# Eight edge tiles of the fast path gathered row by row from the SP queue instead of by the Pool engine's indirect DMAs

A Trainium2 kernel in raw Bass, reviewed for correctness before it was run.

## The reference

~~~python
import numpy as np
import jax
import jax.numpy as jnp
def _softmax(x, axis=-1):
    return jax.nn.softmax(x, axis=axis)
def _gelu(x):
    return jax.nn.gelu(x, approximate=True)
def _silu(x):
    return jax.nn.silu(x)
def _sigmoid(x):
    return jax.nn.sigmoid(x)
def _layernorm(x, axis=-1, eps=1e-05):
    m = jnp.mean(x, axis=axis, keepdims=True)
    v = jnp.var(x, axis=axis, keepdims=True)
    return (x - m) / jnp.sqrt(v + eps)
def _scatter_add(tgt, idx, src, axis=0):
    return tgt.at[idx].add(src)
def _segment_sum(src, seg, n):
    return jax.ops.segment_sum(src, seg, n)
kernel_name = 'mk_gnn_resnorm_d1_gnn_r8_4d5555'
def setup_inputs(seed: int=0):
    np.random.seed(seed)
    _w = jnp.asarray
    def _rec_inputs():
        import jax
        import jax.numpy as jnp
        _gk = jax.random.key(seed)
        x = -0.000202 + 1 * jax.random.normal(jax.random.fold_in(_gk, 1), (12500, 128), jnp.float32)
        src = jax.random.randint(jax.random.fold_in(_gk, 2), (200000,), 0, 12500, jnp.int32)
        dst = jnp.minimum((12500 * jax.random.uniform(jax.random.fold_in(_gk, 3), (200000,)) ** 2.0).astype(jnp.int32), 99999)
        _o = jnp.argsort(dst, stable=True)
        src = src[_o]
        dst = dst[_o]
        edge_type_9 = jax.random.randint(jax.random.fold_in(_gk, 12), (200000,), 0, 9, jnp.int32)
        return (x, src, dst, edge_type_9)
    x, src, dst, edge_type_9 = _rec_inputs()
    def _L0_gnn_setup():
        import jax, jax.numpy as jnp
        import numpy as np
        NUM_EDGE_TYPES = 8
        HIDDEN = 128
        N_NODES = 6250
        N_EDGES = 75000
        def _gru_cell(x, h, W_ih, W_hh, b_ih, b_hh):
            H = h.shape[-1]
            gi = x @ W_ih.T + b_ih
            gh = h @ W_hh.T + b_hh
            i_r, i_z, i_n = (gi[:, :H], gi[:, H:2 * H], gi[:, 2 * H:])
            h_r, h_z, h_n = (gh[:, :H], gh[:, H:2 * H], gh[:, 2 * H:])
            r = jax.nn.sigmoid(i_r + h_r)
            z = jax.nn.sigmoid(i_z + h_z)
            n = jnp.tanh(i_n + r * h_n)
            return (1.0 - z) * n + z * h
        key = jax.random.key(seed)
        ks = jax.random.split(key, 10)
        H = HIDDEN
        h = jax.random.normal(ks[0], (N_NODES, H), dtype=jnp.float32)
        edge_index = jax.random.randint(ks[1], (2, N_EDGES), 0, N_NODES, dtype=jnp.int32)
        edge_type = jax.random.randint(ks[2], (N_EDGES,), 0, NUM_EDGE_TYPES + 1, dtype=jnp.int32)
        s = 1.0 / np.sqrt(H)
        W_msg = jax.random.uniform(ks[3], (H, H), jnp.float32, -s, s)
        b_msg = jax.random.uniform(ks[4], (H,), jnp.float32, -s, s)
        edge_embed = jax.random.normal(ks[5], (NUM_EDGE_TYPES + 1, H), dtype=jnp.float32)
        W_ih = jax.random.uniform(ks[6], (3 * H, H), jnp.float32, -s, s)
        W_hh = jax.random.uniform(ks[7], (3 * H, H), jnp.float32, -s, s)
        b_ih = jax.random.uniform(ks[8], (3 * H,), jnp.float32, -s, s)
        b_hh = jax.random.uniform(ks[9], (3 * H,), jnp.float32, -s, s)
        return {'h': h, 'edge_index': edge_index, 'edge_type': edge_type, 'num_nodes': N_NODES, 'W_msg': W_msg, 'b_msg': b_msg, 'edge_embed': edge_embed, 'W_ih': W_ih, 'W_hh': W_hh, 'b_ih': b_ih, 'b_hh': b_hh}
    _L0_gnn_all = _L0_gnn_setup()
    _L0_gnn_in = {k: v for k, v in _L0_gnn_all.items() if k in ('W_msg', 'b_msg', 'edge_embed', 'W_ih', 'W_hh', 'b_ih', 'b_hh')}
    del _L0_gnn_all
    return {'x': x, 'src': src, 'dst': dst, 'edge_type_9': edge_type_9, 'L0_gnn_W_msg': _L0_gnn_in['W_msg'], 'L0_gnn_b_msg': _L0_gnn_in['b_msg'], 'L0_gnn_edge_embed': _L0_gnn_in['edge_embed'], 'L0_gnn_W_ih': _L0_gnn_in['W_ih'], 'L0_gnn_W_hh': _L0_gnn_in['W_hh'], 'L0_gnn_b_ih': _L0_gnn_in['b_ih'], 'L0_gnn_b_hh': _L0_gnn_in['b_hh']}
def reference(x, src, dst, edge_type_9, L0_gnn_W_msg, L0_gnn_b_msg, L0_gnn_edge_embed, L0_gnn_W_ih, L0_gnn_W_hh, L0_gnn_b_ih, L0_gnn_b_hh):
    import jax
    import jax.numpy as jnp
    def _L0_gnn_ref(h, edge_index, edge_type, num_nodes, W_msg, b_msg, edge_embed, W_ih, W_hh, b_ih, b_hh):
        import jax, jax.numpy as jnp
        import numpy as np
        NUM_EDGE_TYPES = 8
        HIDDEN = 128
        N_NODES = 6250
        N_EDGES = 75000
        def _gru_cell(x, h, W_ih, W_hh, b_ih, b_hh):
            H = h.shape[-1]
            gi = x @ W_ih.T + b_ih
            gh = h @ W_hh.T + b_hh
            i_r, i_z, i_n = (gi[:, :H], gi[:, H:2 * H], gi[:, 2 * H:])
            h_r, h_z, h_n = (gh[:, :H], gh[:, H:2 * H], gh[:, 2 * H:])
            r = jax.nn.sigmoid(i_r + h_r)
            z = jax.nn.sigmoid(i_z + h_z)
            n = jnp.tanh(i_n + r * h_n)
            return (1.0 - z) * n + z * h
        src = edge_index[0]
        dst = edge_index[1]
        src_h = h[src] @ W_msg.T + b_msg
        emb = edge_embed[jnp.clip(edge_type, 0, NUM_EDGE_TYPES)]
        msg = src_h + emb
        messages = jax.ops.segment_sum(msg, dst, num_segments=num_nodes)
        h_new = _gru_cell(messages, h[:num_nodes], W_ih, W_hh, b_ih, b_hh)
        result = jnp.zeros_like(h).at[:num_nodes].set(h_new)
        return result
    edge_index = jnp.stack([src, dst])
    x = _layernorm(x + _L0_gnn_ref(x, edge_index, edge_type_9, 12500, L0_gnn_W_msg, L0_gnn_b_msg, L0_gnn_edge_embed, L0_gnn_W_ih, L0_gnn_W_hh, L0_gnn_b_ih, L0_gnn_b_hh), axis=-1)
    return x
_drawn_inputs = setup_inputs
def setup_inputs(seed=0):
    import zlib
    import numpy as np
    out = dict(_drawn_inputs(seed))
    spreads = {}
    factors = {'L0_gnn_b_ih': 5.821, 'L0_gnn_b_hh': 7.52}
    for name, (base, spread) in spreads.items():
        noise = np.random.default_rng([zlib.crc32(name.encode()), seed]).standard_normal(out[name].shape)
        drawn = base * np.exp(spread * noise) if base else spread * noise
        out[name] = jnp.asarray(drawn.astype(out[name].dtype))
    for name, factor in factors.items():
        out[name] = (out[name] * factor).astype(out[name].dtype)
    return out
~~~

## The kernel before

This version passed the check below.

Parts that the change does not touch are left out, as marked.

~~~python
import math
import concourse.bass as bass
from concourse import mybir
from contextlib import ExitStack
N, H, E, NT = 12500, 128, 200000, 9
P = 128
G = 4
TILES = 1564
ND = 3328
BN = 256
FB = 128
RUN = 16
NQ = ND // FB
CB0 = ND // BN
MOST = 4
HI = 98
HT = NT + 1
HC = HT + HI
TAIL = N - (HI - 1) * P
SPREAD = math.sqrt(E * math.sqrt(ND / N) * (1 - math.sqrt(ND / N)))
T0 = int((E * math.sqrt(ND / N) - 3.5 * SPREAD) // (G * P)) * G
TC = int((E * math.sqrt(ND / N) + 4.5 * SPREAD) // P) + 2
NG = TILES - T0
GROUPS = NG // G
EP = TILES * P
W = 96
NB = 3
RING = 17
OB = 4
KB = 4 * OB
ROUNDS = TILES // RING
GP = 256
R = 4 * BN
NBLK = (N + BN - 1) // BN
ACC = N + 100
DUMP = N
ND2 = 2 * NT
TW = (G - 1) * ND2 + P
BIAS = (32, 64)
EPS = 1e-5
MARGIN = 100.0
PARTS = 49
XU = 4
XB = 3
UNITS = -(-HI // XU)
PRE = UNITS + 2
LEAD = 0
REST = 10
AHEAD = 3
SWITCH = 22
FIRST = 4
STEPS = (3, 4)
READY = 10
SHIFT = 5
TURN_AT = (15, 18, 21, 22)
BY_ACT = 2
SUM_AT = 19
EARLIER = 0.15
XS = 3 * HI * H // 2
BW = HC * FB // 2
SETTLED = (0.02, 0.06, 0.10)
CLEAR = 0.17
# ... lines 63 to 68 left out
ALU = mybir.AluOpType
ACT = mybir.ActivationFunctionType
AX = mybir.AxisListType.X
ET = mybir.EngineType
# ... lines 73 to 101 left out
RUNS = even_blocks()
NODES = [r * RUN + k for r in RUNS for k in range(RUN)]
PLACE = {n: i for i, n in enumerate(NODES)}
DS = [(n, m, k, tiles) for r in RUNS for n, m, tiles in windows_of(r) for k in range(tiles)]
SLOTS_N = len(DS)
J = -(-SLOTS_N // P)
PIECES = [(0, 4), (4, 8), (8, J)]
TURNS = [(a, min(a + 4, J)) for a in range(0, J, 4)]
BANKS = ND // MOST
# ... lines 111 to 119 left out
BANK_LAST = {b: e for e in range(SLOTS_N) for b, _, _, _ in pieces(e)}
# ... lines 121 to 128 left out
TOLD = frozenset(told_slots())
TOLD_BY = [1 + sum(t < e for t in TOLD) for e in range(SLOTS_N)]
# ... lines 131 to 136 left out
STAGES = ("cn", "hh", "su", "rz", "t2", "th", "yt", "bn", "sd", "ln")
SLOTS = (("cn",), ("hh",), ("su", "rz"), ("t2", "th", "zero"), ("yt",), (), ("bn",), ("sd",), ("ln",))
# ... lines 139 to 225 left out
    assert place(known) - margin(known) >= BN * z
    items += [it for a in active for slot in a for it in slot]
    ub += [float(clear - W)] * 3
    lb += [float(BN * y)] + [float(BN * z)] * 2
    a, b, c = range(GROUPS - 3, GROUPS)
    items += [("hh", y, y), ("G", a), ("GA", a), ("end",), ("cn", y, y), ("hh", z, z), ("G", b), ("GA", b),
              ("su", y, y), ("rz", y, y), ("t2", y, y), ("th", y, y), ("G", c), ("GA", c), ("end",), ("cn", z, z),
              ("su", z, z), ("yt", y, y), ("bn", y, y), ("rz", z, z), ("t2", z, z), ("th", z, z),
              ("yt", z, z), ("bn", z, z), ("sd", y, y), ("sd", z, z), ("ln", y, y), ("ln", z, z)]
    return items, lb, ub, late
SECOND = (NBLK - 3, NBLK - 1)
ITEMS, LB, UB, LATE = schedule()
WG = [width(g) for g in range(GROUPS)]
ORDER = [it[2] for it in ITEMS if it[0] == "hh"]
POS = {b: i for i, b in enumerate(ORDER)}
STORES = [BN // RUN if b < CB0 else 2 if b == NBLK - 1 else 1 for b in ORDER]
def stored(i):
    return 16 * sum(STORES[i % 2:i + 1:2])
def updates_before():
    n, start, out = 0, 0, {}
    for it in ITEMS:
        if it[0] in ("G", "end"):
            start = n
        if it[0] in ("cn", "su"):
            out[(it[0], it[1])] = start
        out[it] = n
        if it[0] == "wrap":
            start = n + 2
        n += 1 if it[0] == "GA" or it[0] == "zero" and it[2] + R // BN < NBLK else 2 if it[0] == "wrap" else 0
    return out
BEFORE = updates_before()
def table_of(i, slow):
    return 0 if not slow and ORDER[i] < CB0 else 1
def counted(i, slow):
    return sum(table_of(j, slow) for j in range(i + 1))
def last_count(i, slow):
    return max([j + 1 for j in range(i) if table_of(j, slow)], default=0)
def gnn_kernel(nc, x, xT, xN, srcT, dstT, typT, dstG, dstC, dstS, dstB, rec, srcA, typA, dstE, low, table, masks,
               wmsg, bmsg, embT, wihT, whhT, bih, bhh, out):
    ctx = ExitStack()
    with ctx:
        def sb(name, shape, dt=F32):
            return ctx.enter_context(nc.sbuf_tensor(name, shape, dt))
        def pb(name, shape):
            return ctx.enter_context(nc.psum_tensor(name, shape, F32))
        def sem(name):
            return ctx.enter_context(nc.semaphore(name))
        mem = sb("mem", [P, XS + 2 * (R + W) + 2 * BW])
        xs = mem[:, 0:XS].bitcast(BF16).rearrange("p (h c f) -> p h c f", c=3, h=HI)
        ring = mem[:, XS:XS + 2 * (R + W)].rearrange("p (a n) -> p a n", a=2)
        bw = [mem[:, XS + 2 * (R + W) + k * BW:XS + 2 * (R + W) + (k + 1) * BW] for k in range(2)]
        Bb = [b.bitcast(F16).rearrange("p (h d) -> p h d", h=HC) for b in bw]
        whole = mem[:, 0:2 * ACC].rearrange("p (a n) -> p a n", a=2)
# ... lines 279 to 317 left out
        junk = ohk[:, :, :].rearrange("p k n -> p (k n)")
        chk = junk[0:1, 0:6 * GROUPS].bitcast(F32)
        ohl = sb("ohl", [P, KB, P], BF16)
        head = ohl[:, :, :].rearrange("p k n -> p (k n)").bitcast(F32)
        tab = head[:, 0:4 * J]
        thr, off, end, keys = (tab[:, k * J:(k + 1) * J] for k in range(4))
        cnt1, cnt2, blkI, recP = (head[:, k * J:(k + 1) * J] for k in range(4, 8))
        blkI, recP = blkI.bitcast(I32), recP.bitcast(I32)
        badc = head[:, 8 * J:9 * J + 2]
        sel = sb("sel", [P, NT - 1 + P], BF16)
        added = sb("added", [P, H])
        tohs = sb("tohs", [P, ND2])
        spare = sb("spare", [P, 1])
        mm = sb("mm", [P, 2, 2])
        wms = sb("wms", [P, H])
        embs = sb("embs", [P, ND2])
        bmc = sb("bmc", [P, 1])
        mask = sb("mask", [P, 2])
        wih = sb("wih", [P, 3 * H])
        wihc = sb("wihc", [P, 3 * H])
        whh = sb("whh", [P, 3 * H])
        emw = sb("emw", [P, 4 * H], F32R)
        cnts = sb("cnts", [P, 2, BN], F32R)
        eps = sb("eps", [P, 1])
        xb = sb("xb", [P, 2, BN])
        arena = sb("arena", [P, 8 * BN])
        x1 = arena[:, :].rearrange("p (c n) -> p c n", c=4)
        rz = arena[:, 0:2 * BN].rearrange("p (s n) -> p s n", s=2)
        tn = arena[:, 2 * BN:4 * BN].rearrange("p (a s h) -> p a s h", a=2, s=2)
        y = arena[:, 4 * BN:5 * BN].rearrange("p (s h) -> p s h", s=2)
        spill = sb("spill", [P, BN])
        rows = arena[:, 0:4 * BN].rearrange("p (a g) -> p a g", a=2)
        yos = [t.rearrange("p (s h) -> p s h", s=2) for t in (arena[:, 5 * BN:6 * BN], spill[:, :])]
        den = arena[:, 6 * BN:7 * BN]
        xn = arena[:, 7 * BN:8 * BN].rearrange("p (s h) -> p s h", s=2)
# ... lines 353 to 369 left out
        x_d = nc.dram_tensor("x_split", (N, 3 * H), BF16, kind="Internal").ap()
        g_d = nc.dram_tensor("g_scratch", (2 * GP,), F32, kind="Internal").ap()
        psb = pb("psb", [P, NB, 512])
        psf = pb("psf", [P, 512])
        table_bank = pb("table_bank", [P, 512])
        psg = pb("psg", [P, 512])
        pAB = pb("pAB", [P, 2, 512])
        xbank = [pAB[:, 0, :], pAB[:, 1, :], psf[:, :]]
        numbers_words = table_bank[:, 0:MOST * HC // 2]
        count_up = numbers_words.bitcast(F16)
        pAB1 = psb[:, 0:2, :]
        g2 = psg[:, 0:2 * W].rearrange("p (a w) -> p a w", a=2)
        g2s = psg[:, 0:2 * P].rearrange("p (a w) -> p a w", a=2)
        names = ("s_idx s_gl s_dt s_tl s_lb s_w s_io s_id s_d s_mg s_sg s_bg s_fl s_tab s_dc s_so "
                 "s_blk s_ptr s_z s_bad s_sum s_prm s_tm s_te s_cp s_si s_st "
                 "s_bi s_em s_cn s_used s_oh s_acc s_ok s_kd s_eb s_fd s_toh s_tr s_sl s_main "
                 "s_e18 s_wp s_wc s_xn s_hh s_pm s_rz s_t2 s_n s_y s_mv s_sd s_ln s_xc s_p1 s_xe s_p2 s_xl s_xw s_nid s_sc s_tt s_xt s_tv").split()
        S = {n: sem(n) for n in names}
        s_g = [sem(f"s_g{i}") for i in range(RING)]
        s_o = [sem(f"s_o{i}") for i in range(2)]
        s_x = [sem(f"s_x{i}") for i in range(2)]
        s_xd = [sem(f"s_xd{i}") for i in range(4)]
        s_fine = [sem(f"s_fine{i}") for i in range(len(PIECES))]
        s_rec = [sem(f"s_rec{i}") for i in range(len(PIECES))]
        def xg32(slot):
            return xg[:, slot, 0:2 * H].bitcast(F32)
        def onehots(g):
            w = WG[g]
            f = ohs[:, g % AHEAD, 0:G * w]
            halves = f.bitcast(BF16).rearrange("p (g w k) -> p g w k", g=G, k=2)
            return f.rearrange("p (g w) -> p g w", g=G), halves[:, :, :, 1]
        def second(i, slow):
# ... lines 402 to 420 left out
        def store(sp, i):
            b = ORDER[i]
            n0 = b * BN
            yo = yos[i % 2]
            sp.wait_ge(S["s_ln"], i + 1)
            if b < CB0:
                for k in range(BN // RUN):
# ... lines 428 to 436 left out
        def _(sp):
            sp.dma_start(coarseI, dstC.partition_broadcast(P)).then_inc(S["s_dc"], 16)
            def load_x(u):
                if u >= 4:
                    sp.wait_ge(S["s_p1"], u - 3)
                h0, h1 = unit(u)
                full = min(h1, HI - 1)
# ... lines 444 to 449 left out
            load_x(1)
            sp.dma_start(gI[:, :, :], dstG).then_inc(S["s_gl"], 16)
            load_x(2)
            load_x(3)
            sp.dma_start(typI, typT).then_inc(S["s_tl"], 16)
            sp.dma_start(sortI, dstS).then_inc(S["s_so"], 16)
            sp.dma_start(dstI, dstT).then_inc(S["s_dt"], 16)
            sp.dma_start(lbF, low).then_inc(S["s_lb"], 16)
            for u in range(4, UNITS):
                load_x(u)
            sp.wait_ge(S["s_fl"], 1)
            bad = read_flag(ET.SP)
            def split_out(u):
                h0, h1 = unit(u)
                full = min(h1, HI - 1)
                sp.wait_ge(S["s_xl"], u + 1)
                sp.dma_start(x_d[h0 * P:full * P, :].rearrange("(h p) f -> p h f", p=P),
                             xs[:, h0:full, :, :].rearrange("p h c f -> p h (c f)")).then_inc(S["s_xw"], 16)
                if full < h1:
                    sp.dma_start(x_d[full * P:N, :],
                                 xs[0:TAIL, full, :, :].rearrange("p c f -> p (c f)")).then_inc(S["s_xw"], 16)
            def finish(slow):
                sp.wait_ge(S["s_xl"], UNITS)
                for i, b in enumerate(ORDER):
                    if i > 1:
                        sp.wait_ge(S["s_hh"], i - 1)
                    sp.dma_start(xb[:, i % 2, :], xT[:, b * BN:(b + 1) * BN]).then_inc(s_x[i % 2], 16)
                    if second(i, slow):
                        if gone(i, slow):
                            sp.wait_ge(S["s_y"], gone(i, slow))
                        else:
                            sp.wait_ge(S["s_fd"], NQ)
                        sp.dma_start(xn1[:, :, :], xN[b]).then_inc(S["s_xt"], 16)
                    else:
                        if i:
                            sp.wait_ge(S["s_y"], gone(i, slow))
                        sp.dma_start(xn[:, :, :], xN[b]).then_inc(S["s_xn"], 16)
                    if 1 < i < NBLK - 2:
                        store(sp, i - 2)
                for i in range(NBLK - 4, NBLK):
                    store(sp, i)
                for i in (NBLK - 2, NBLK - 1):
                    sp.wait_ge(s_o[i % 2], stored(i))
            with sp.If(bad == 0):
                for u in range(UNITS):
                    split_out(u)
                finish(False)
            with sp.Else():
                finish(True)
        @block.gpsimd
        def _(pool):
            pool.iota(iota[:, :], [[1, MOST * HC]], base=0, channel_multiplier=0,
                      allow_small_or_imprecise_dtypes=True).then_inc(S["s_io"], 1)
            pool.memset(ident[:, :], 0.0).then_inc(S["s_id"], 1)
            pool.wait_ge(S["s_id"], 1)
            pool.affine_select(out=ident[:, :], in_=ident[:, :], compare_op=ALU.not_equal, fill=1.0,
                               base=0, pattern=[[-1, P]], channel_multiplier=1).then_inc(S["s_id"], 1)
            pool.memset(ring[:, :, :], 0.0).then_inc(S["s_z"], 1)
            pool.memset(tohb[:, :, :], 0.0).then_inc(S["s_z"], 1)
            pool.memset(cnts[:, :, :].bitcast(F32), 0.0).then_inc(S["s_z"], 1)
            pool.memset(sel[:, :], 0.0).then_inc(S["s_z"], 1)
            pool.wait_ge(S["s_z"], 4)
            ones = [sel[:, NT - 1:NT], sel[:, ND2 - 1:ND2]] + [cnts[p:p + 1, :, :].bitcast(F32) for p in BIAS]
            for k, t in enumerate(ones):
                pool.memset(t, 1.0).then_inc(S["s_z"], 1)
                pool.wait_ge(S["s_z"], 5 + k)
            pool.wait_ge(S["s_idx"], 16)
            def gather(p, split, idx=idx):
                if p >= RING:
                    pool.wait_ge(S["s_used"], p - RING + 1)
                pool.indirect_dma_start(
                    out=xg[:, p % RING, :] if split else xg32(p % RING), out_offset=None, in_=x_d if split else x,
                    in_offset=bass.IndirectOffsetOnAxis(ap=idx[:, p:p + 1], axis=0),
                ).then_inc(s_g[p % RING], 16)
            for p in range(FIRST):
                gather(p, False)
            for k, (j0, j1) in enumerate(PIECES):
                pool.wait_ge(S["s_blk"], k + 1)
                for j in range(j0, j1):
                    pool.indirect_dma_start(out=fineI[:, j, :], out_offset=None, in_=dstB,
                                            in_offset=bass.IndirectOffsetOnAxis(ap=blkI[:, j:j + 1], axis=0)
                                            ).then_inc(s_fine[k], 16)
            for k, (j0, j1) in enumerate(PIECES):
                pool.wait_ge(S["s_ptr"], k + 1)
                for j in range(j0, j1):
                    pool.indirect_dma_start(out=recI[:, j, :, :].rearrange("p e c -> p (e c)"), out_offset=None,
                                            in_=rec, in_offset=bass.IndirectOffsetOnAxis(ap=recP[:, j:j + 1], axis=1)
                                            ).then_inc(s_rec[k], 16)
            for p in range(FIRST, SWITCH * G):
                gather(p, False)
            pool.wait_ge(S["s_fl"], 1)
            bad = read_flag(ET.Pool)
            with pool.If(bad == 0):
                pool.wait_ge(S["s_xw"], 16 * (UNITS + 1))
                for p in range(SWITCH * G, NG):
                    gather(p, True)
            with pool.Else():
                pool.wait_ge(S["s_si"], 16)
                for p in range(SWITCH * G, TILES):
                    gather(p, False, slow_idx)
        @block.vector
        def _(v):
            cnt = [0]
            def link(ins):
                cnt[0] += 1
                ins.then_inc(S["s_d"], 1)
                v.wait_ge(S["s_d"], cnt[0])
            def more(ins):
                cnt[0] += 1
                ins.then_inc(S["s_d"], 1)
            def settle():
                v.wait_ge(S["s_d"], cnt[0])
            v.wait_ge(S["s_id"], 2)
            v.tensor_scalar(pid[:, :], ident[:, :], 1.0, None, ALU.mult)
            v.tensor_scalar(nid[:, :], ident[:, :], -1.0, None, ALU.mult).then_inc(S["s_nid"], 1)
            more(v.memset(one[:, :], 1.0))
            more(v.memset(eps[:, :], EPS))
# ... lines 567 to 608 left out
            v.tensor_reduce(mm[:, 0, :], gI, AX, ALU.min)
            v.tensor_reduce(mm[:, 1, :], gI, AX, ALU.max).then_inc(S["s_mg"], 1)
            pointers(1)
            v.wait_ge(S["s_tl"], 16)
# ... lines 613 to 649 left out
            v.wait_ge(S["s_em"], 16 * 2)
            v.tensor_scalar(embs[:, :], embs[:, :], bmc[:, 0:1], None, ALU.add).then_inc(S["s_e18"], 1)
            v.wait_ge(s_rec[2], 16 * (PIECES[2][1] - PIECES[2][0]))
            v.tensor_tensor(badc[:, 0:J], recI[:, :, P - 1, 1], end, ALU.is_lt).then_inc(S["s_bad"], 1)
# ... lines 654 to 656 left out
            link(v.tensor_reduce(vi[:, 4:5], vi[:, 0:4], AX, ALU.add))
            v.tensor_scalar(flag[:, :], vi[:, 4:5], 100.0, None, ALU.min).then_inc(S["s_fl"], 1)
            for a in range(BY_ACT, len(TURNS)):
                j0, j1 = TURNS[a]
                cols, n = slice(j0 * P, j1 * P), (j1 - j0) * P
                for c in range(3):
                    i = 3 * a + c
                    v.wait_ge(S["s_tm"], i + 1)
                    if c < 2:
                        v.tensor_copy(prm[:, c, cols, :], psb[:, i % NB, 0:n].unsqueeze(2).to_broadcast([P, n, 2])
                                      ).then_inc(S["s_tv"], 1)
                    else:
                        v.tensor_copy(sort[:, cols], psb[:, i % NB, 0:n]).then_inc(S["s_tv"], 1)
            v.wait_ge(S["s_z"], 8)
            v.wait_ge(S["s_fl"], 1)
            bad = read_flag(ET.DVE)
            def weights():
                v.wait_ge(S["s_wp"], 1)
                v.wait_ge(S["s_bi"], 16 * 2)
                v.wait_ge(S["s_w"], 16 * 4)
# ... lines 677 to 687 left out
                v.scalar_tensor_tensor(out=emw[:, :], in0=emw[:, :].bitcast(F32), scalar=mask[:, 0:1], in1=rest,
                                       op0=ALU.mult, op1=ALU.add).then_inc(S["s_wc"], 1)
            def final(kind, i, b, slow, seen):
                n0 = b * BN
                if kind == "cn":
                    if not table_of(i, slow):
                        return
                    if last_count(i, slow):
                        v.wait_ge(S["s_pm"], last_count(i, slow))
                    if not slow:
                        v.wait_ge(S["s_acc"], seen)
# ... lines 699 to 748 left out
            with v.If(bad == 0):
# ... lines 750 to 792 left out
                def consume(it):
# ... lines 794 to 810 left out
                    elif it[0] == "S":
# ... lines 812 to 815 left out
                        v.tensor_reduce(added[:, :], psf[:, 0:3 * H].rearrange("p (c f) -> p f c", c=3), AX, ALU.add
                                        ).then_inc(S["s_sc"], 1)
                    elif it[0] == "weights":
                        weights()
# ... lines 820 to 835 left out
            with v.Else():
                cnt[0] = linked
                settle()
                for done in ("s_p1", "s_p2", "s_xe", "s_xl"):
                    v.wait_ge(S[done], UNITS)
                v.wait_ge(S["s_prm"], len(PIECES))
                v.wait_ge(S["s_te"], 3 * BY_ACT)
                v.wait_ge(S["s_tv"], 3 * (len(TURNS) - BY_ACT))
                link(v.memset(mem[:, 0:2 * ACC], 0.0))
                v.wait_ge(S["s_st"], 16)
# ... lines 846 to 871 left out
        def _(pe):
            def split(t):
                if t < UNITS:
                    h0, h1 = unit(t)
                    m = (h1 - h0) * H
                    pe.wait_ge(s_xd[t % 4], 16 * (t // 4 + 1) + (16 if h1 == HI else 0))
                    if t >= XB:
                        pe.wait_ge(S["s_xl"], t - XB + 1)
                    pe.matmul(xbank[t % XB][:, 0:m], ident[:, :], x1[:, t % 4, 0:m], start=True, stop=True,
                              skip_group_check=True)
                    pe.wait_ge(S["s_xc"], t + 1)
                    pe.matmul(xbank[t % XB][:, 0:m], nid[:, :], xs[:, h0:h1, 0, :], start=False,
                              stop=True, skip_group_check=True).then_inc(S["s_p1"], 1)
                if 1 <= t <= UNITS:
                    h0, h1 = unit(t - 1)
                    m = (h1 - h0) * H
                    pe.wait_ge(S["s_xe"], t)
                    pe.matmul(xbank[(t - 1) % XB][:, 0:m], nid[:, :], xs[:, h0:h1, 1, :], start=False,
                              stop=True, skip_group_check=True).then_inc(S["s_p2"], 1)
            pe.wait_ge(S["s_id"], 2)
            pe.wait_ge(S["s_nid"], 1)
            def turn(a):
                j0, j1 = TURNS[a]
                pe.wait_ge(S["s_prm"], min(a, len(PIECES) - 1) + 1)
                for c in range(3):
                    i = 3 * a + c
                    if i >= NB + 3 * BY_ACT:
                        pe.wait_ge(S["s_tv"], i - NB - 3 * BY_ACT + 1)
                    elif i >= NB:
                        pe.wait_ge(S["s_te"], i - NB + 1)
                    for j in range(j0, j1):
                        ins = pe.matmul(psb[:, i % NB, (j - j0) * P:(j - j0 + 1) * P], pre[:, c, j, :], pid[:, :],
                                        start=True, stop=True, skip_group_check=True)
                    ins.then_inc(S["s_tm"], 1)
            for t in range(PRE):
                split(t)
                if t in TURN_AT:
                    turn(TURN_AT.index(t))
                if t == SUM_AT:
                    pe.wait_ge(S["s_bad"], 1)
                    pe.matmul(psg[0:1, 2 * P:2 * P + J + 2], one[:, :], badc, start=True, stop=True,
                              skip_group_check=True).then_inc(S["s_sum"], 1)
            pe.wait_ge(S["s_fl"], 1)
            bad = read_flag(ET.PE)
            def weights():
                pe.wait_ge(S["s_w"], 16 * 4)
                pe.wait_ge(S["s_e18"], 1)
                pe.wait_ge(S["s_xl"], UNITS)
                pe.matmul(pAB[:, 0, 0:3 * H], wms[:, :], wih[:, :], start=True, stop=True, skip_group_check=True)
                pe.matmul(pAB[0:ND2, 1, 0:3 * H], embs[:, :], wih[:, :], start=True, stop=True,
                          skip_group_check=True).then_inc(S["s_wp"], 1)
            def final(kind, i, b, slow, seen):
                pAB = buffers(i, slow)[0]
                if kind == "hh":
                    if second(i, slow) and not gone(i, slow):
                        pe.wait_ge(S["s_eb"], BANKS)
                    elif i:
                        pe.wait_ge(S["s_t2"], gone(i, slow))
                    else:
                        pe.wait_ge(S["s_wc"], 1)
                    pe.wait_ge(s_x[i % 2], 16 * (i // 2 + 1))
                    for s in range(2):
                        ins = pe.matmul(pAB[:, s, H:4 * H], xb[:, i % 2, s * P:(s + 1) * P], whh[:, :], start=True, stop=False,
                                        skip_group_check=True)
                    ins.then_inc(S["s_hh"], 1)
                elif kind == "su":
                    if slow:
# ... lines 939 to 949 left out
                    for s in range(2):
                        ins = pe.matmul(pAB[:, s, :], cnts[:, table_of(i, slow), s * P:(s + 1) * P], emw[:, :],
                                        start=False, stop=True, skip_group_check=True)
                    ins.then_inc(S["s_pm"], 1)
            with pe.If(bad == 0):
                pe.wait_ge(S["s_id"], 2)
                for it in ITEMS:
                    if it[0] == "G":
                        g = it[1]
                        w = WG[g]
                        oh, oh16 = onehots(g)
                        pe.wait_ge(S["s_oh"], g + 1)
                        if g:
                            pe.wait_ge(S["s_acc"], BEFORE[("GA", g - 1)] + 1)
                        for j in range(G):
                            p = g * G + j
                            pe.wait_ge(s_g[p % RING], 16 * (p // RING + 1))
                            if g < SWITCH:
                                ins = pe.matmul(g2[:, 0, 0:w], xg32(p % RING), oh[:, j, :], start=(j == 0),
                                                stop=(j == G - 1), skip_group_check=True)
                            else:
                                for c in range(3):
                                    ins = pe.matmul(g2[:, 0, 0:w], xg[:, p % RING, c * H:(c + 1) * H], oh16[:, j, :],
                                                    start=(j == 0 and c == 0), stop=(j == G - 1 and c == 2),
                                                    skip_group_check=True)
                        for j in range(G):
                            ins = pe.matmul(g2[:, 1, 0:w], tohb[:, g % AHEAD, j * ND2:j * ND2 + P], oh16[:, j, :], start=False,
                                            stop=(j == G - 1), skip_group_check=True)
                        ins.then_inc(S["s_used"], G)
                    elif it[0] == "B":
                        e = it[1]
                        _, _, k, tiles = DS[e]
                        if e == 0:
                            pe.wait_ge(S["s_te"], 3 * BY_ACT)
                            pe.wait_ge(S["s_tv"], 3 * (len(TURNS) - BY_ACT))
                        if e % OB == 0:
                            pe.wait_ge(S["s_ok"], e // OB + 1)
                        for bank, held, d, m in pieces(e):
# ... lines 988 to 992 left out
                        if e in TOLD:
                            ins.then_inc(S["s_kd"], 1)
                    elif it[0] == "F":
                        _, q, f = it
                        if f == 0:
                            pe.wait_ge(S["s_eb"], (q + 1) * FB // MOST)
                            if q == 0:
                                pe.wait_ge(S["s_xl"], UNITS)
                            else:
                                pe.wait_ge(S["s_cp"], q)
# ... lines 1003 to 1007 left out
                        if f == PARTS - 1:
                            for t in range(NT):
                                ins = pe.matmul(psf[:, 3 * H:3 * H + FB], sel[:, NT - 1 - t:NT - 1 - t + P], Bb[q % 2][:, t, :], start=False,
                                                stop=(t == NT - 1), skip_group_check=True)
                            ins.then_inc(S["s_fd"], 1)
                    elif it[0] == "T":
                        q = it[1]
                        pe.wait_ge(S["s_sc"], q + 1)
                        pe.matmul(psf[:, 0:FB], added[:, :], ident[:, :], start=True, stop=True, skip_group_check=True
                                  ).then_inc(S["s_tt"], 1)
                    elif it[0] == "weights":
                        weights()
                    elif it[0] in STAGES:
                        final(*it, False, BEFORE[(it[0], it[1])] if it[0] == "su" else 0)
            with pe.Else():
                pe.wait_ge(S["s_id"], 2)
                pe.drain().then_inc(S["s_tr"], 1)
                with pe.Fori(0, ROUNDS) as i:
                    for s in range(RING):
                        t = i * RING + s
                        pe.wait_ge(s_g[s], (i + 1) * 16)
                        pe.wait_ge(S["s_toh"], t + 1)
                        pe.wait_ge(S["s_sl"], t + 1)
                        pe.transpose(g2s[:, 0, :], xg32(s), ident[:, :]).then_inc(S["s_used"], 1)
                        pe.transpose(g2s[0:ND2, 1, :], tohs[:, :], ident[:, :]).then_inc(S["s_tr"], 1)
                weights()
# ... lines 1034 to 1037 left out
        def _(act):
            act.dma_start(idx[:, :], srcT).then_inc(S["s_idx"], 16)
            act.dma_start(tab, table).then_inc(S["s_tab"], 16)
            act.dma_start(embs[:, :], embT).then_inc(S["s_em"], 16)
            act.dma_start(bmc[:, :], bmsg).then_inc(S["s_em"], 16)
            act.dma_start(wms[:, :], wmsg).then_inc(S["s_w"], 16)
            act.dma_start(wih[:, :], wihT).then_inc(S["s_w"], 16)
            act.dma_start(whh[:, :], whhT).then_inc(S["s_w"], 16)
            act.dma_start(mask[:, :], masks).then_inc(S["s_w"], 16)
            def split(t):
                if t < UNITS:
                    h0, h1 = unit(t)
                    act.wait_ge(s_xd[t % 4], 16 * (t // 4 + 1) + (16 if h1 == HI else 0))
                    act.copy(xs[:, h0:h1, 0, :], x1[:, t % 4, 0:(h1 - h0) * H].rearrange("p (h f) -> p h f", f=H)
                             ).then_inc(S["s_xc"], 1)
                for back, c, done, ready in ((1, 1, "s_xe", "s_p1"), (2, 2, "s_xl", "s_p2")):
                    if back <= t < UNITS + back:
                        h0, h1 = unit(t - back)
                        act.wait_ge(S[ready], t - back + 1)
                        act.copy(xs[:, h0:h1, c, :], xbank[(t - back) % XB][:, 0:(h1 - h0) * H]
                                 .rearrange("p (h f) -> p h f", f=H)).then_inc(S[done], 1)
            def turned(a):
                j0, j1 = TURNS[a]
                cols, n = slice(j0 * P, j1 * P), (j1 - j0) * P
# ... lines 1062 to 1083 left out
            def final(kind, i, slow):
                pAB, rz, tn, _, _ = buffers(i, slow)
                _, mv, sd, _ = stats(i, slow)
                if kind == "rz":
                    act.wait_ge(S["s_pm"], i + 1)
                    if gone(i, slow):
                        act.wait_ge(S["s_y"], gone(i, slow))
                    act.activation(rz[:, :, :], pAB[:, :, H:3 * H], ACT.Sigmoid).then_inc(S["s_rz"], 1)
                elif kind == "th":
                    act.wait_ge(S["s_t2"], i + 1)
                    act.activation(tn[:, 1, :, :], tn[:, 1, :, :], ACT.Tanh).then_inc(S["s_n"], 1)
                elif kind == "sd":
                    act.wait_ge(S["s_mv"], i + 1)
                    if gone(i, slow):
                        act.wait_ge(S["s_ln"], gone(i, slow))
                    act.activation(sd[:, :], mv[:, :, 1], ACT.Sqrt, bias=eps[:, 0:1]).then_inc(S["s_sd"], 1)
            with act.If(bad == 0):
                for it in ITEMS:
# ... lines 1102 to 1113 left out
                    elif it[0] == "C":
                        q = it[1]
                        o = q % 2 * FB
                        act.wait_ge(S["s_tt"], q + 1)
                        if q >= 2:
                            act.wait_ge(S["s_pm"], POS[q // 2 - 1] + 1)
                        act.copy(cnts[0:ND2, 0, o:o + FB], psf[0:ND2, 3 * H:3 * H + FB])
                        act.copy(den[:, o:o + FB], psf[:, 0:FB]).then_inc(S["s_cp"], 1)
                    elif it[0] in STAGES:
                        final(it[0], it[1], False)
            with act.Else():
                act.wait_ge(S["s_prm"], len(PIECES))
                act.dma_start(slow_idx, srcA).then_inc(S["s_si"], 16)
                act.dma_start(slow_tI, typA).then_inc(S["s_st"], 16)
                for i, b in enumerate(ORDER):
                    for s in STAGES:
                        final(s, i, True)
def kernel(x, src, dst, edge_type_9, L0_gnn_W_msg, L0_gnn_b_msg, L0_gnn_edge_embed, L0_gnn_W_ih,
# ... lines 1132 to 1135 left out
    cut = T0 * P
    def lay(a):
        return np.ascontiguousarray(a)
    def turned(a, fill):
        a = np.asarray(a)
        return np.concatenate([a[cut:], np.full(EP - E, fill, a.dtype), a[:cut]])
# ... lines 1142 to 1147 left out
    padded = repeated(dst, EP + 1)
    records = np.stack([repeated(src, EP), repeated(dst, EP), repeated(typ, EP)], axis=1)
    placed = np.zeros((NBLK * BN, H), np.float32)
    placed[:N] = x[NODES + list(range(ND, N))]
    order = [2, 0, 1]
    def gates(a, n):
        return np.asarray(a).reshape(3, H, -1)[n].reshape(3 * H, -1).T
    def bias(a, first, blank):
        return lay(np.insert(np.asarray(a).reshape(3, H)[first], blank, 0.0, axis=0).reshape(4 * H))
    def rows(a, fill, part):
        return lay(turned(a, fill)[part].reshape(-1, P).T)
    arrays = {
        "x": lay(x),
        "xT": lay(placed.T),
        "xN": lay(placed.reshape(NBLK, 2, P, H).transpose(0, 2, 1, 3).reshape(NBLK, P, 2, H)),
        "srcT": rows(src, 0, sparse),
        "dstT": rows(dst, -1, sparse),
        "typT": rows(typ, 0, sparse),
        "dstG": repeated(dst[cut:], GP * G * P).reshape(P, 2, G * P),
        "dstC": lay(dst[:TC * P:P]),
        "dstS": lay(np.lib.stride_tricks.sliding_window_view(padded, TILES + 1)[::TILES]),
        "dstB": lay(padded[:TC * P].reshape(TC, P)),
        "rec": lay(records.reshape(TILES, 3 * P)),
        "srcA": by_tile(src, 0),
        "typA": by_tile(typ, 0),
        "dstE": turned(dst, DUMP).reshape(1, EP),
        "low": np.array([LB + UB + [float(w) for w in WG]], np.float32),
        "table": np.array(slot_table(), np.float32),
        "masks": np.array([[float(p < NT or p == BIAS[0]), float(NT <= p < ND2 or p == BIAS[1])] for p in range(P)],
                          np.float32),
        "wmsg": lay(np.asarray(L0_gnn_W_msg)),
# ... lines 1179 to 1186 left out
    args = [nc.dram_tensor(f"in_{k}", a.shape, mybir.dt.from_np(a.dtype), kind="ExternalInput").ap()
            for k, a in arrays.items()]
    out = nc.dram_tensor("out_0", (N, H), F32, kind="ExternalOutput").ap()
# ... lines 1190 to 1193 left out
~~~

## The change

The Pool engine's indirect gathers set the pace of the fast path, so eight of the 764 sparse tiles are taken off it. SP reads their source indices from a small table `srcR` into registers and issues one plain DMA per row from `x_d` into a two-slot buffer `rowx`, in small batches between its usual loads and stores. The buffers lie over `wms` and `wih`, which are free once the weights are combined. The remaining tiles are renumbered densely through `BY_POOL` and `PLACE_OF`, so the gather ring stays full.

~~~diff
--- before.py
+++ after.py
@@ -16,8 +16,11 @@
 HI = 98
 HT = NT + 1
 HC = HT + HI
 TAIL = N - (HI - 1) * P
+BY_ROW = 8
+FINALS = 5
+PER = 9
 SPREAD = math.sqrt(E * math.sqrt(ND / N) * (1 - math.sqrt(ND / N)))
 T0 = int((E * math.sqrt(ND / N) - 3.5 * SPREAD) // (G * P)) * G
 TC = int((E * math.sqrt(ND / N) + 4.5 * SPREAD) // P) + 2
 NG = TILES - T0
@@ -237,8 +240,20 @@
 ITEMS, LB, UB, LATE = schedule()
 WG = [width(g) for g in range(GROUPS)]
 ORDER = [it[2] for it in ITEMS if it[0] == "hh"]
 POS = {b: i for i, b in enumerate(ORDER)}
+def row_groups():
+    out = []
+    for j in range(BY_ROW):
+        last = ORDER[2 + FINALS * (j + 1) - 1]
+        at = next(k for k, it in enumerate(ITEMS) if it[0] == "ln" and it[1] == POS[last])
+        out.append(1 + next(it[1] for it in ITEMS[at:] if it[0] == "G"))
+    return out
+ROW_G = row_groups()
+ROW_OF = {g * G + G - 1: j for j, g in enumerate(ROW_G)}
+BY_POOL = [p for p in range(NG) if p not in ROW_OF]
+PLACE_OF = {p: n for n, p in enumerate(BY_POOL)}
+assert min(ROW_G) >= SWITCH and max(ROW_G) < GROUPS - 3 and 3 * FINALS * PER >= P
 STORES = [BN // RUN if b < CB0 else 2 if b == NBLK - 1 else 1 for b in ORDER]
 def stored(i):
     return 16 * sum(STORES[i % 2:i + 1:2])
 def updates_before():
@@ -259,9 +274,9 @@
 def counted(i, slow):
     return sum(table_of(j, slow) for j in range(i + 1))
 def last_count(i, slow):
     return max([j + 1 for j in range(i) if table_of(j, slow)], default=0)
-def gnn_kernel(nc, x, xT, xN, srcT, dstT, typT, dstG, dstC, dstS, dstB, rec, srcA, typA, dstE, low, table, masks,
+def gnn_kernel(nc, x, xT, xN, srcR, srcT, dstT, typT, dstG, dstC, dstS, dstB, rec, srcA, typA, dstE, low, table, masks,
                wmsg, bmsg, embT, wihT, whhT, bih, bhh, out):
     ctx = ExitStack()
     with ctx:
         def sb(name, shape, dt=F32):
@@ -329,12 +344,14 @@
         tohs = sb("tohs", [P, ND2])
         spare = sb("spare", [P, 1])
         mm = sb("mm", [P, 2, 2])
         wms = sb("wms", [P, H])
+        row_i = wms[0:1, :].bitcast(I32)
         embs = sb("embs", [P, ND2])
         bmc = sb("bmc", [P, 1])
         mask = sb("mask", [P, 2])
         wih = sb("wih", [P, 3 * H])
+        rowx = wih[:, :].bitcast(BF16).rearrange("p (k c) -> p k c", k=2)
         wihc = sb("wihc", [P, 3 * H])
         whh = sb("whh", [P, 3 * H])
         emw = sb("emw", [P, 4 * H], F32R)
         cnts = sb("cnts", [P, 2, BN], F32R)
@@ -382,9 +399,9 @@
         g2s = psg[:, 0:2 * P].rearrange("p (a w) -> p a w", a=2)
         names = ("s_idx s_gl s_dt s_tl s_lb s_w s_io s_id s_d s_mg s_sg s_bg s_fl s_tab s_dc s_so "
                  "s_blk s_ptr s_z s_bad s_sum s_prm s_tm s_te s_cp s_si s_st "
                  "s_bi s_em s_cn s_used s_oh s_acc s_ok s_kd s_eb s_fd s_toh s_tr s_sl s_main "
-                 "s_e18 s_wp s_wc s_xn s_hh s_pm s_rz s_t2 s_n s_y s_mv s_sd s_ln s_xc s_p1 s_xe s_p2 s_xl s_xw s_nid s_sc s_tt s_xt s_tv").split()
+                 "s_e18 s_wp s_wc s_xn s_hh s_pm s_rz s_t2 s_n s_y s_mv s_sd s_ln s_xc s_p1 s_xe s_p2 s_xl s_xw s_nid s_sc s_tt s_xt s_tv s_ri s_row").split()
         S = {n: sem(n) for n in names}
         s_g = [sem(f"s_g{i}") for i in range(RING)]
         s_o = [sem(f"s_o{i}") for i in range(2)]
         s_x = [sem(f"s_x{i}") for i in range(2)]
@@ -467,14 +484,35 @@
                              xs[:, h0:full, :, :].rearrange("p h c f -> p h (c f)")).then_inc(S["s_xw"], 16)
                 if full < h1:
                     sp.dma_start(x_d[full * P:N, :],
                                  xs[0:TAIL, full, :, :].rearrange("p c f -> p (c f)")).then_inc(S["s_xw"], 16)
+            sent, nodes = [0], {}
+            def by_row(count):
+                for n in range(sent[0], min(sent[0] + count, BY_ROW * P)):
+                    j, r = divmod(n, P)
+                    if n == 0:
+                        sp.wait_ge(S["s_wc"], 1)
+                        sp.wait_ge(S["s_xw"], 16 * (UNITS + 1))
+                    if r == 0:
+                        if j >= 2:
+                            sp.wait_ge(S["s_used"], G * (ROW_G[j - 2] + 1))
+                        sp.dma_start(row_i, srcR[j:j + 1, :]).then_inc(S["s_ri"], 16)
+                        sp.wait_ge(S["s_ri"], 16 * (j + 1))
+                    if r % 4 == 0:
+                        _, vals = nc.values_load_multi_w_load_instructions(
+                            row_i[0:1, r:r + 4], engines=[ET.SP], min_val=0, max_val=N - 1,
+                            skip_runtime_bounds_check_because="a source is a node")
+                        nodes.update(enumerate(vals))
+                    sp.dma_start(rowx[r:r + 1, j % 2, :], x_d[bass.ds(nodes[r % 4], 1), :]).then_inc(S["s_row"], 16)
+                    sent[0] = n + 1
             def finish(slow):
                 sp.wait_ge(S["s_xl"], UNITS)
                 for i, b in enumerate(ORDER):
                     if i > 1:
                         sp.wait_ge(S["s_hh"], i - 1)
                     sp.dma_start(xb[:, i % 2, :], xT[:, b * BN:(b + 1) * BN]).then_inc(s_x[i % 2], 16)
+                    if not slow and i >= 2:
+                        by_row(PER)
                     if second(i, slow):
                         if gone(i, slow):
                             sp.wait_ge(S["s_y"], gone(i, slow))
                         else:
@@ -483,10 +521,14 @@
                     else:
                         if i:
                             sp.wait_ge(S["s_y"], gone(i, slow))
                         sp.dma_start(xn[:, :, :], xN[b]).then_inc(S["s_xn"], 16)
+                    if not slow and i >= 2:
+                        by_row(PER)
                     if 1 < i < NBLK - 2:
                         store(sp, i - 2)
+                    if not slow and i >= 2:
+                        by_row(PER)
                 for i in range(NBLK - 4, NBLK):
                     store(sp, i)
                 for i in (NBLK - 2, NBLK - 1):
                     sp.wait_ge(s_o[i % 2], stored(i))
@@ -513,15 +555,16 @@
             for k, t in enumerate(ones):
                 pool.memset(t, 1.0).then_inc(S["s_z"], 1)
                 pool.wait_ge(S["s_z"], 5 + k)
             pool.wait_ge(S["s_idx"], 16)
-            def gather(p, split, idx=idx):
-                if p >= RING:
-                    pool.wait_ge(S["s_used"], p - RING + 1)
+            def gather(p, split, idx=idx, n=None):
+                n = p if n is None else n
+                if n >= RING:
+                    pool.wait_ge(S["s_used"], (BY_POOL[n - RING] if split else n - RING) + 1)
                 pool.indirect_dma_start(
-                    out=xg[:, p % RING, :] if split else xg32(p % RING), out_offset=None, in_=x_d if split else x,
+                    out=xg[:, n % RING, :] if split else xg32(n % RING), out_offset=None, in_=x_d if split else x,
                     in_offset=bass.IndirectOffsetOnAxis(ap=idx[:, p:p + 1], axis=0),
-                ).then_inc(s_g[p % RING], 16)
+                ).then_inc(s_g[n % RING], 16)
             for p in range(FIRST):
                 gather(p, False)
             for k, (j0, j1) in enumerate(PIECES):
                 pool.wait_ge(S["s_blk"], k + 1)
@@ -540,10 +583,10 @@
             pool.wait_ge(S["s_fl"], 1)
             bad = read_flag(ET.Pool)
             with pool.If(bad == 0):
                 pool.wait_ge(S["s_xw"], 16 * (UNITS + 1))
-                for p in range(SWITCH * G, NG):
-                    gather(p, True)
+                for n in range(SWITCH * G, len(BY_POOL)):
+                    gather(BY_POOL[n], True, n=n)
             with pool.Else():
                 pool.wait_ge(S["s_si"], 16)
                 for p in range(SWITCH * G, TILES):
                     gather(p, False, slow_idx)
@@ -962,15 +1005,21 @@
                         if g:
                             pe.wait_ge(S["s_acc"], BEFORE[("GA", g - 1)] + 1)
                         for j in range(G):
                             p = g * G + j
-                            pe.wait_ge(s_g[p % RING], 16 * (p // RING + 1))
+                            if p in ROW_OF:
+                                pe.wait_ge(S["s_row"], 16 * P * (ROW_OF[p] + 1))
+                                parts = rowx[:, ROW_OF[p] % 2, :]
+                            else:
+                                n = PLACE_OF[p]
+                                pe.wait_ge(s_g[n % RING], 16 * (n // RING + 1))
+                                parts = xg[:, n % RING, :]
                             if g < SWITCH:
                                 ins = pe.matmul(g2[:, 0, 0:w], xg32(p % RING), oh[:, j, :], start=(j == 0),
                                                 stop=(j == G - 1), skip_group_check=True)
                             else:
                                 for c in range(3):
-                                    ins = pe.matmul(g2[:, 0, 0:w], xg[:, p % RING, c * H:(c + 1) * H], oh16[:, j, :],
+                                    ins = pe.matmul(g2[:, 0, 0:w], parts[:, c * H:(c + 1) * H], oh16[:, j, :],
                                                     start=(j == 0 and c == 0), stop=(j == G - 1 and c == 2),
                                                     skip_group_check=True)
                         for j in range(G):
                             ins = pe.matmul(g2[:, 1, 0:w], tohb[:, g % AHEAD, j * ND2:j * ND2 + P], oh16[:, j, :], start=False,
@@ -1159,8 +1208,9 @@
     arrays = {
         "x": lay(x),
         "xT": lay(placed.T),
         "xN": lay(placed.reshape(NBLK, 2, P, H).transpose(0, 2, 1, 3).reshape(NBLK, P, 2, H)),
+        "srcR": lay(np.stack([turned(src, 0)[p * P:(p + 1) * P] for p in sorted(ROW_OF)])),
         "srcT": rows(src, 0, sparse),
         "dstT": rows(dst, -1, sparse),
         "typT": rows(typ, 0, sparse),
         "dstG": repeated(dst[cut:], GP * G * P).reshape(P, 2, G * P),
~~~

## The check

The check is the build for the chip, then a run in the instruction-level simulator with its race detector on. The run must end, and the outputs must be finite and agree with the reference within bounds. The ways it can end:

A. it passes
B. a data race: two accesses to the same memory (SBUF, PSUM or DRAM) that nothing orders, a PSUM bank conflict among them
C. a semaphore race: a wait that different increments can meet, or an increment or clear that is not ordered with a wait and can change what the wait sees
D. deadlock or hang: instructions wait on each other for ever, whether the build finds the cycle, the simulator stops, or the run times out
E. NaN or inf turns up in an output or on the way
F. wrong values: finite, but they differ from the reference by more than the check allows
G. a read of memory that was never written or still holds another tile's data, or an access out of bounds
H. the build refuses the kernel: no space, an operand or instruction that the hardware rules do not allow, or a check of the builder such as low-precision accumulation
I. the chip stops the program with an error

## The review, before the run

**Renumbered ring.** `T0` is 800, `NG` 764 and `GROUPS` 191. Pool fills slot `n % RING`, and PE waits `s_g[n % RING]` for `16 * (n // RING + 1)` with `n = PLACE_OF[p]`, so the two agree. Reuse waits `s_used >= BY_POOL[n - RING] + 1`. PE adds `G` per group, so that value is reached only after the group holding that tile. `min(ROW_G) >= SWITCH` keeps `n == p` in the unsplit part. The slow path still has `n = p`. Safe.

**Data and layout.** `wih` as BF16 is 768 columns, which makes two slots of 384, the width of an `x_d` row. `srcR` takes `turned(src, 0)[p*P:(p+1)*P]`, so row r lands on partition r, as `idx[:, p]` does. The dictionary order matches the new signature. Safe.

**Borrowed `wms` and `wih`.** They are read by the two matmuls in PE `weights()`, which raise `s_wp`. DVE waits for that and later raises `s_wc`, and SP waits `s_wc >= 1` before its first row. `x_d` is complete at `16 * (UNITS + 1)`, which is 26 DMAs. The shown code has no later reader. Safe as far as shown.

**`row_i`.** Each load is followed by `sp.wait_ge(S["s_ri"], 16 * (j + 1))`. SP's own register loads precede the next overwrite in program order. Safe.

**Slot reuse of `rowx`.** Tile j waits `s_used >= G * (ROW_G[j - 2] + 1)`, so the PE reads of tile j-2 are finished. Safe.

**Deadlock.** From i = 2, SP sends 27 rows per block. Tile 0's last row, n = 127, goes out at i = 6 after `store(sp, 4)`, which needs only `s_ln >= 5`. PE waits for it after `ln` of position 6. Tile 7 needs row 1023, which falls at i = 39, before `ln` of 41. In the other direction, tile 2 starts at i = 11 and needs the group after `ln` of 6. Tile 7 starts at i = 35 and needs the group after `ln` of 31. About four blocks of slack exceed the pipeline's likely depth. No cycle found.

**Build.** 256 loads of four registers on SP depend on register reuse. The count on `s_row` reaches 16 * 128 * 8 = 16384, far above any other semaphore here. Neither looks plainly illegal.

**`s_row`, the least trusted place.** All 1024 row DMAs do `.then_inc(S["s_row"], 16)`, and PE waits `16 * P * (ROW_OF[p] + 1)`. The first wait is for 2048 and is meant to cover tile 0's 128 rows.

Tile 1 has no `s_used` gate, because that starts at `j >= 2`. Its rows begin with n = 128 in the last batch of i = 6, which sends 126 to 134. So seven tile-1 rows go out in the same batch as the last tile-0 rows, and more follow at i = 7. SP never waits on `s_row`. The `s_ri` wait between the tiles waits for the index load and counts no increment of `s_row`.

Nothing therefore orders tile 1's increments after PE's wait for 2048. For example, 121 finished rows of tile 0 plus seven of tile 1 also give 2048. The same holds later. Tile 2 waits only for PE's use of tile 0, while tile 1's wait for 4096 may still be pending. Only the last wait, 16384, has no later increment to confuse it.

Sharing a queue does not help. The Trainium skill's "DMA: Bandwidth & Descriptors" says completion is not FIFO per issuing engine, and that a semaphore shared by DMAs in flight can reach its count before the earlier transfer has landed. The rest of the kernel avoids this shape: `s_fine` and `s_rec` have one semaphore per piece, `s_g` one per ring slot, and `s_x` alternates with a gate on `s_hh`.

In simulated time tile 0 should land long before PE asks for it, so the numbers would likely be right. The exposure is to the race detector, as an ambiguous wait, or as a data race on `rowx` if it reports memory first.

A 0.19, B 0.08, C 0.58, D 0.04, E 0.01, F 0.02, G 0.01, H 0.06, I 0.01

Forecast: C

## The result

The version failed with a semaphore race.

~~~text
SemaphoreRace: PE (I-28943) waits for semaphore $166 s_row >= 2048, which can be met by SP (I-187) (incremented it to 16), SP (I-192) (incremented it to 32), SP (I-197) (incremented it to 48), SP (I-202) (incremented it to 64), SP (I-216) (incremented it to 80), SP (I-221) (incremented it to 96), SP (I-226) (incremented it to 112), SP (I-231) (incremented it to 128), SP (I-245) (incremented it to 144), SP (I-252) (incremented it to 160), SP (I-257) (incremented it to 176), SP (I-262) (incremented it to 192), SP (I-276) (incremented it to 208), SP (I-281) (incremented it to 224), SP (I-286) (incremented it to 240), SP (I-291) (incremented it to 256), SP (I-305) (incremented it to 272), SP (I-310) (incremented it to 288), SP (I-317) (incremented it to 304), SP (I-322) (incremented it to 320), SP (I-336) (incremented it to 336), SP (I-341) (incremented it to 352), SP (I-346) (incremented it to 368), SP (I-351) (incremented it to 384), SP (I-365) (incremented it to 400), SP (I-370) (incremented it to 416), SP (I-375) (incremented it to 432), SP (I-382) (incremented it to 448), SP (I-396) (incremented it to 464), SP (I-401) (incremented it to 480), SP (I-406) (incremented it to 496), SP (I-411) (incremented it to 512), SP (I-425) (incremented it to 528), SP (I-430) (incremented it to  [cut]
~~~

## The repair

A later version passed the same check. Against the failing version:

~~~diff
--- before.py
+++ after.py
@@ -394,21 +394,22 @@
         xbank = [pAB[:, 0, :], pAB[:, 1, :], psf[:, :]]
         numbers_words = table_bank[:, 0:MOST * HC // 2]
         count_up = numbers_words.bitcast(F16)
         pAB1 = psb[:, 0:2, :]
         g2 = psg[:, 0:2 * W].rearrange("p (a w) -> p a w", a=2)
         g2s = psg[:, 0:2 * P].rearrange("p (a w) -> p a w", a=2)
         names = ("s_idx s_gl s_dt s_tl s_lb s_w s_io s_id s_d s_mg s_sg s_bg s_fl s_tab s_dc s_so "
                  "s_blk s_ptr s_z s_bad s_sum s_prm s_tm s_te s_cp s_si s_st "
                  "s_bi s_em s_cn s_used s_oh s_acc s_ok s_kd s_eb s_fd s_toh s_tr s_sl s_main "
-                 "s_e18 s_wp s_wc s_xn s_hh s_pm s_rz s_t2 s_n s_y s_mv s_sd s_ln s_xc s_p1 s_xe s_p2 s_xl s_xw s_nid s_sc s_tt s_xt s_tv s_ri s_row").split()
+                 "s_e18 s_wp s_wc s_xn s_hh s_pm s_rz s_t2 s_n s_y s_mv s_sd s_ln s_xc s_p1 s_xe s_p2 s_xl s_xw s_nid s_sc s_tt s_xt s_tv s_ri").split()
         S = {n: sem(n) for n in names}
         s_g = [sem(f"s_g{i}") for i in range(RING)]
+        s_row = [sem(f"s_row{i}") for i in range(2)]
         s_o = [sem(f"s_o{i}") for i in range(2)]
         s_x = [sem(f"s_x{i}") for i in range(2)]
         s_xd = [sem(f"s_xd{i}") for i in range(4)]
         s_fine = [sem(f"s_fine{i}") for i in range(len(PIECES))]
         s_rec = [sem(f"s_rec{i}") for i in range(len(PIECES))]
         def xg32(slot):
             return xg[:, slot, 0:2 * H].bitcast(F32)
         def onehots(g):
             w = WG[g]
@@ -496,19 +497,19 @@
                         if j >= 2:
                             sp.wait_ge(S["s_used"], G * (ROW_G[j - 2] + 1))
                         sp.dma_start(row_i, srcR[j:j + 1, :]).then_inc(S["s_ri"], 16)
                         sp.wait_ge(S["s_ri"], 16 * (j + 1))
                     if r % 4 == 0:
                         _, vals = nc.values_load_multi_w_load_instructions(
                             row_i[0:1, r:r + 4], engines=[ET.SP], min_val=0, max_val=N - 1,
                             skip_runtime_bounds_check_because="a source is a node")
                         nodes.update(enumerate(vals))
-                    sp.dma_start(rowx[r:r + 1, j % 2, :], x_d[bass.ds(nodes[r % 4], 1), :]).then_inc(S["s_row"], 16)
+                    sp.dma_start(rowx[r:r + 1, j % 2, :], x_d[bass.ds(nodes[r % 4], 1), :]).then_inc(s_row[j % 2], 16)
                     sent[0] = n + 1
             def finish(slow):
                 sp.wait_ge(S["s_xl"], UNITS)
                 for i, b in enumerate(ORDER):
                     if i > 1:
                         sp.wait_ge(S["s_hh"], i - 1)
                     sp.dma_start(xb[:, i % 2, :], xT[:, b * BN:(b + 1) * BN]).then_inc(s_x[i % 2], 16)
                     if not slow and i >= 2:
                         by_row(PER)
@@ -1001,19 +1002,19 @@
                         g = it[1]
                         w = WG[g]
                         oh, oh16 = onehots(g)
                         pe.wait_ge(S["s_oh"], g + 1)
                         if g:
                             pe.wait_ge(S["s_acc"], BEFORE[("GA", g - 1)] + 1)
                         for j in range(G):
                             p = g * G + j
                             if p in ROW_OF:
-                                pe.wait_ge(S["s_row"], 16 * P * (ROW_OF[p] + 1))
+                                pe.wait_ge(s_row[ROW_OF[p] % 2], 16 * P * (ROW_OF[p] // 2 + 1))
                                 parts = rowx[:, ROW_OF[p] % 2, :]
                             else:
                                 n = PLACE_OF[p]
                                 pe.wait_ge(s_g[n % RING], 16 * (n // RING + 1))
                                 parts = xg[:, n % RING, :]
                             if g < SWITCH:
                                 ins = pe.matmul(g2[:, 0, 0:w], xg32(p % RING), oh[:, j, :], start=(j == 0),
                                                 stop=(j == G - 1), skip_group_check=True)
                             else:
~~~

## Why

**The fault.** All 1024 row DMAs raise one semaphore: `sp.dma_start(rowx[r:r + 1, j % 2, :], ...).then_inc(S["s_row"], 16)`. PE tells the tiles apart only by the running total: `pe.wait_ge(S["s_row"], 16 * P * (ROW_OF[p] + 1))`. For tile 0 that is 16 * 128 = 2048, the value in the tool's message.

A running total shows that tile 0 has landed only if no later tile's increment can arrive until all of tile 0's have arrived or PE has passed that wait. To the race detector, nothing ensures either. The gate written for the row tiles is `if j >= 2: sp.wait_ge(S["s_used"], G * (ROW_G[j - 2] + 1))`. It keeps tile j out of the slot of tile j-2, but it does not hold tile 1 back until PE has taken tile 0.

**The count.** SP sends 3 * `PER` = 27 rows per block from i = 2. Block i = 6 sends rows 108 to 134, and its last batch sends 126 to 134. Rows 126 and 127 finish tile 0; rows 128 to 134 belong to tile 1.

SP waits only for `s_ri` between the two tiles, which concerns the index load. So, as the race detector judges it, increments of both tiles may meet PE's wait on one counter. For example, 121 rows of tile 0 plus 7 of tile 1 also make 2048.

The same holds for each later pair. Tile 2 is released by PE's use of tile 0, while PE's wait for 4096 may still lie ahead. Only the wait for 16384 needs every increment there is.

Many increments on one wait are not the offence in themselves. The kernel also waits for 16 * 26 on `s_xw`, and for several DMAs on `s_rec[2]`, and it passed before this change with those in place. The offence is that more increments can arrive before the wait is passed than the wait needs, and that to the detector nothing orders the extra ones after those it needs.

The visible part of the message lists rising totals from 16 up and is cut before it reaches 2048. That tile 1's DMAs can help to meet this wait therefore follows from the code, not from the printed text.

**The repair.** Three lines do the work together:
- `s_row = [sem(f"s_row{i}") for i in range(2)]`;
- the increment on `s_row[j % 2]`;
- the wait `s_row[ROW_OF[p] % 2]` for `16 * P * (ROW_OF[p] // 2 + 1)`.

Tile 1 now counts on the other semaphore. The next tile on the first one is tile 2, and the unchanged `s_used` gate holds it until the PE group that used tile 0 has finished, which comes after PE's wait in PE's own order. So exactly 128 increments can reach `s_row[0]` before 2048 is needed. The argument repeats for each later tile on either semaphore.

This is a cure. The wait now proves that all 128 rows of its tile have landed.

Removing `S["s_row"]` from the name list is only tidying. The renumbered Pool ring, the overlay of `rowx` and `row_i` on the weights, `srcR`, the batches and the `s_used` gate are unchanged in the version that passed, so none of them is the cause by itself.

**Not settled.** No run shows whether the numbers would have come out right despite the race. Nor does any run show whether a total of 16384 on one semaphore is acceptable; the repaired maximum is 8192.

## On a chip

The Trainium skill's "DMA: Bandwidth & Descriptors" reports that when DMAs in flight share a semaphore, later completions can fill an earlier count, with stale partitions seen on trn2. Here the wait on `s_ri` between tiles makes that unlikely: its index load is issued behind the previous tile's rows on the same queue, and the same page has an engine's increment land after that engine's earlier writes. The schedule is meant to have SP issue a tile's rows before PE asks for them.

## The review in hindsight

The review was right. The deciding step was "Tile 1 has no `s_used` gate, because that starts at `j >= 2`", followed by the count that puts rows 126 to 134 in one batch. That showed which increments could stand in for tile 0's missing ones, at exactly the threshold the tool later named, 2048.

It also kept two questions apart that are easy to merge. The `s_used` gate was found sufficient against overwriting a `rowx` slot too early and insufficient for the counter, and the repair bears out both: the gate stays and only the counter is split. The comparison with `s_fine`, `s_g` and `s_x` pointed to the form the repair took.

Its finding of no cycle in the SP schedule is also supported, since the repaired version keeps that schedule and passes.

## What to carry to other kernels

When a buffer has several slots filled by asynchronous DMAs, check the counter separately from the slots. For each wait, list every increment that may be issued before the waiter passes, leave out those ordered after all the increments it counts, and require that the total does not exceed the wait's value. A reuse gate two fills back keeps a slot of a two-slot buffer from being overwritten too early, but a shared running total can then count two fills at once. One semaphore per slot, with the same reuse gate, made the count exact here.
